# A change to a kernel

A Trainium2 kernel in raw Bass. Each change is traced through the code before it is run; then its result is given, and at the end why.

## The inputs

From the reference program:

~~~python
kernel_name = 'mk_adj_preln_d2_adj_r2_39f15f'
~~~

The reference program's inputs, by name, type and shape:

~~~text
x: float32 [32, 256, 512]
adj: float32 [256, 256]
L0_gnn_wq: float32 [256]
L0_gnn_wk: float32 [256]
L0_gnn_bm: float32 [256]
L1_gnn_W_lang: float32 [512, 512]
L1_gnn_W_grav: float32 [512, 512]
L1_gnn_W_V: float32 [512, 512]
L1_gnn_W_O: float32 [512, 512]
L1_gnn_gate_logit: float32 []
L1_gnn_log_sigma: float32 []
~~~

## The kernel

This version passes the check below. Parts that the changes do not touch are left out, as marked.

~~~python
import concourse.bass as bass
from concourse import mybir
from contextlib import ExitStack
def adjacency_two_layer_kernel(nc: bass.Bass, x, adj, adj_ext, bm, w_lang_t, w_grav_t, w_v, w_o_t,
                               gate_logit, log_sigma, out):
    fp32, fp32r = mybir.dt.float32, mybir.dt.float32r
    ALU = mybir.AluOpType
    ACT = mybir.ActivationFunctionType
    AX = mybir.AxisListType
    B, C, N = x.shape
    PAIRS = B // 2
    CB, NB = C // 128, N // 128
    LN_EPS, TINY = 1e-5, 1e-8
    SLOPE = 0.01
    CE = C + 2
    with ExitStack() as ctx:
        def sb(name, shape, dt=fp32):
            return ctx.enter_context(nc.sbuf_tensor(name, shape, dt))
        def sem(name):
            return ctx.enter_context(nc.semaphore(name))
        wl_hi, wl_lo = sb("wl_hi", [128, NB, N], fp32r), sb("wl_lo", [128, NB, N], fp32r)
        wg_hi, wg_lo = sb("wg_hi", [128, NB, N], fp32r), sb("wg_lo", [128, NB, N], fp32r)
# ... lines 23 to 39 left out
        rz_row = sb("rz_row", [128, N])
        x1 = sb("x1", [128, 2, CB, N])
        keep = sb("keep", [128, 2, CB, N])
        h2 = sb("h2", [128, 2, CB, N])
# ... lines 44 to 46 left out
        g_l = sb("g_l", [128, 2, CB, C])
# ... lines 48 to 74 left out
        bank = [ctx.enter_context(nc.psum_tensor(f"bank{j}", [128, 512], fp32)) for j in range(8)]
        ae_f = h2[:, 0, :, 0:CE]
        L0_BANK, SUM_BANK, L1_BANK = bank[0:2], bank[2:4], bank[4:8]
        HT_BANK = [L1_BANK[j] for j in (0, 1, 2, 3)]
        ZL_BANK = [L1_BANK[j] for j in (0, 1, 0, 1)]
        KT_BANK = [L1_BANK[j] for j in (2, 3)]
        V_BANK = [L1_BANK[j] for j in (2, 3, 0, 3)]
        GL_BANK = [L1_BANK[j] for j in (1, 2)]
        ZG_BANK = [L1_BANK[j] for j in (3, 0, 1, 2)]
        GG_BANK = [L1_BANK[j] for j in (0, 1)]
        ROW_BANK = [L1_BANK[j] for j in (2, 3)]
# ... lines 86 to 130 left out
        s_v = sem("s_v")
        s_vhi, s_vlo = sem("s_vhi"), sem("s_vlo")
        s_gl, s_gg = sem("s_gl"), sem("s_gg")
        s_glc, s_ggc = sem("s_glc"), sem("s_ggc")
        s_sql, s_sqg = sem("s_sql"), sem("s_sqg")
# ... lines 136 to 153 left out
        def run(eng, step):
            step(-1, False, False, True, True)
            step(0, False, True, True, True)
            with eng.Fori(1, PAIRS - 2) as i:
                step(i, True, True, True, True)
            step(PAIRS - 2, True, True, True, False)
            step(PAIRS - 1, True, True, False, False)
            step(PAIRS, True, False, False, False)
# ... lines 162 to 164 left out
        def _(sp):
            def load(p, b):
                sp.dma_start(x_in[:, b], x_v[bass.ds(2 * p + b, 1)].rearrange("b p t n -> p (b t) n")
                             ).then_inc(s_xin[b], 16)
            def store(i, b):
                sp.wait_ge(s_out, 4 * i + 2 * b + 2)
                sp.dma_start(out_v[bass.ds(2 * i + b, 1)].rearrange("b p t n -> p (b t) n"), keep[:, b]
                             ).then_inc(s_stored[b], 16)
# ... lines 173 to 179 left out
            sp.dma_start(keep[:].rearrange("p b t n -> p (b t) n"),
                         w_v.rearrange("(t p) n -> p t n", p=128)).then_inc(s_w[0], 16)
            sp.dma_start(x1[:].rearrange("p b t n -> p (b t) n"),
                         w_o_t.rearrange("(t p) n -> p t n", p=128)).then_inc(s_w[1], 16)
            sp.dma_start(p_f[:], w_lang_t.rearrange("(t p) n -> p t n", p=128)).then_inc(s_w[2], 16)
# ... lines 185 to 187 left out
            def step(i, late, l1, l0, ahead):
                p = i + 1
                for b in range(2):
                    if late:
                        store(i - 1, b)
                    if ahead:
                        sp.wait_ge(s_x1, 2 * p + b + 1)
                        load(p + 1, b)
# ... lines 196 to 209 left out
            def norm_scale(layer, p, b):
                n = 2 * p + b + 1
                j = 2 * layer + b
                pool.wait_ge(s_var[layer], n)
                pool.tensor_tensor(rstd[:, j], var[:, j], minus_half[:], ALU.pow).then_inc(s_rstd[layer], 1)
                pool.wait_ge(s_rstd[layer], n)
                pool.tensor_tensor(nmr[:, j], nmean[:, j], rstd[:, j], ALU.mult).then_inc(s_nmr[layer], 1)
            def h_low(p, b):
                pool.wait_ge(s_hhi, 2 * p + b + 1)
                pool.wait_ge(s_ha, 8 * p + 4 * b)
                pool.tensor_tensor(h_lo[:], h[:], h_hi[:].bitcast(fp32), ALU.subtract).then_inc(s_hlo, 1)
            def p_total(p, b):
                n = 6 * p + 3 * b
                pool.wait_ge(s_pf, 8 * p + 4 * b + 2)
                pool.wait_ge(s_tt, 2 * p + b)
                pool.tensor_tensor(p_sum[:], p_f[:, 0], p_f[:, 1], ALU.add).then_inc(s_part, 1)
                for j in range(2, NB):
                    pool.wait_ge(s_pf, 8 * p + 4 * b + j + 1)
                    pool.wait_ge(s_part, n + j - 1)
                    pool.tensor_tensor(p_sum[:], p_sum[:], p_f[:, j], ALU.add).then_inc(s_part, 1)
            def mask_scaled(i, b):
                pool.wait_ge(s_rows, 2 * i + b + 1)
                for t in range(CB):
                    last = pool.tensor_tensor(k_f[:, b, t], adjz[:, t], rows[:, b, 0], ALU.mult)
                last.then_inc(s_mrn, 1)
            def inverse_norm(i, b):
                pool.wait_ge(s_sqlm, 2 * i + b + 1)
                pool.tensor_tensor(r_norm[:, b], sq_lm[:, b], minus_half[:], ALU.pow).then_inc(s_rn, 1)
            def step(i, late, l1, l0, ahead):
                p = i + 1
                if late:
                    mask_scaled(i - 1, 0)
                    mask_scaled(i - 1, 1)
                if l0:
                    p_total(p, 0)
                    norm_scale(0, p, 1)
                    h_low(p, 1)
                    norm_scale(1, p, 0)
                if l1:
                    inverse_norm(i, 0)
                    inverse_norm(i, 1)
                if l0:
                    p_total(p, 1)
                if ahead:
                    norm_scale(0, p + 1, 0)
                    h_low(p + 1, 0)
                if l0:
                    norm_scale(1, p, 1)
# ... lines 258 to 261 left out
        def _(act):
            def copy(o, i):
                return act.activation(o, i, ACT.Copy)
# ... lines 265 to 268 left out
            def h_make(p, b):
                n = 2 * p + b
                act.wait_ge(s_xin[b], 16 * p + 16)
                act.wait_ge(s_nmr[0], n + 1)
                act.wait_ge(s_hlo, n)
                for t in range(CB):
                    last = act.activation(h[:, t], x_in[:, b, t], ACT.Relu, scale=rstd[:, b, t:t + 1],
                                          bias=nmr[:, b, t:t + 1])
                last.then_inc(s_h, 1)
                act.wait_ge(s_h, n + 1)
                act.wait_ge(s_ha, 8 * p + 4 * b)
                copy(h_hi[:], h[:]).then_inc(s_hhi, 1)
            def ha_high(p, b):
                act.wait_ge(s_num, 4 * p + 2 * b)
                for j in range(NB):
                    act.wait_ge(s_hab, 8 * p + 4 * b + j + 1)
                    copy(ha_hi[:, j], hab[:, j % 2]).then_inc(s_hahi, 1)
            def columns(p, b):
                act.wait_ge(s_arg, 2 * p + b + 1)
                act.activation(col_v[:, b], k_pos[:, b], ACT.Exp, scale=SLOPE - 1.0)
                act.activation(col_a[:, b], q_less[:, b], ACT.Exp)
                act.activation(col_b[:, b], q_less[:, b], ACT.Exp, scale=SLOPE).then_inc(s_cols, 1)
            def v_rows(p, b):
                act.wait_ge(s_vt, 2 * p + b + 1)
                act.wait_ge(s_pf, 8 * p + 4 * b)
                copy(v_row[:], L0_BANK[1][:]).then_inc(s_vrow, 1)
            def p_high(p, b):
                act.wait_ge(s_num, 4 * p + 2 * b)
                for j in range(NB):
                    act.wait_ge(s_pf, 8 * p + 4 * b + j + 1)
                    copy(p_hi[:, j], p_f[:, j]).then_inc(s_phi, 1)
            def rz_rows(p, b):
                act.wait_ge(s_rzt, 2 * p + b + 1)
                act.wait_ge(s_y, 4 * p + 2 * b)
                copy(rz_row[:], L0_BANK[1][:]).then_inc(s_rz, 1)
            def h2_make(p, b):
                act.wait_ge(s_nmr[1], 2 * p + b + 1)
                act.wait_ge(s_x1, 2 * p + b + 1)
                act.wait_ge(s_ht, 4 * p)
                for t in range(CB):
                    last = act.activation(h2[:, b, t], x1[:, b, t], ACT.Relu, scale=rstd[:, 2 + b, t:t + 1],
                                          bias=nmr[:, 2 + b, t:t + 1])
                last.then_inc(s_h2, 1)
            def ht_high(i):
                for f in range(2 * CB):
                    act.wait_ge(s_ht, 4 * i + f + 1)
                    act.wait_ge(s_v, 4 * i)
                    act.wait_ge(s_zg, 4 * i)
                    copy(ht_hi[:, :, f * 128:(f + 1) * 128],
                         HT_BANK[f][:].rearrange("p (t n) -> p t n", t=NB)).then_inc(s_hthi, 1)
            def z_high(i, kind, e, s_z, psum):
                act.wait_ge(s_z, 4 * i + e + 1)
                if kind == 0:
                    act.wait_ge(s_gg, 2 * i)
                else:
                    act.wait_ge(s_gl, 2 * i + 2)
                copy(z_hi[:, e], psum[:]).then_inc(s_zhi, 1)
            def v_high(i, f, late):
                act.wait_ge(s_v, 4 * i + f + 1)
                if late:
                    act.wait_ge(s_kv, 4 * i - 2 + f // 2 * 2)
                copy(v_hi[:, f], V_BANK[f][:]).then_inc(s_vhi, 1)
            def gram_copy(i, b, g, psum, s_g, s_copied):
                act.wait_ge(s_g, 2 * i + b + 1)
                act.wait_ge(s_k, 4 * i)
                copy(g[:, b].rearrange("p t n -> p (t n)"), psum[:]).then_inc(s_copied, 1)
            def kt_high(i, b):
                act.wait_ge(s_kt, 2 * i + b + 1)
                act.wait_ge(s_kv, 4 * i)
                copy(kt_hi[:, b].rearrange("p t n -> p (t n)"), KT_BANK[b][:]).then_inc(s_kthi, 1)
            def row_copy(i, b):
                act.wait_ge(s_bc, 2 * i + b + 1)
                act.wait_ge(s_mrn, 2 * i)
                act.wait_ge(s_dist, 2 * i)
                copy(rows[:, b].rearrange("p t n -> p (t n)"), ROW_BANK[b][:]).then_inc(s_rows, 1)
            def exponentials(i, b):
                act.wait_ge(s_dist, 2 * i + b + 1)
                act.wait_ge(s_csq, 2 * i + b + 1)
                act.wait_ge(s_gate, 7)
                for t in range(CB):
                    act.activation(g_g[:, b, t], g_g[:, b, t], ACT.Exp, scale=sig[:, 4:5],
                                   bias=c_sq[:, b, t:t + 1]).then_inc(s_exp, 1)
            def keep_copy(i, b):
                act.wait_ge(s_x1, 2 * i + b + 1)
                act.wait_ge(s_stored[b], 16 * i)
                copy(keep[:, b], x1[:, b]).then_inc(s_keep, 1)
            def step(i, late, l1, l0, ahead):
                p = i + 1
                if l0:
                    ha_high(p, 0)
                if late:
                    exponentials(i - 1, 0)
                if l1:
                    ht_high(i)
                    z_high(i, 0, 0, s_zl, ZL_BANK[0])
                if l0:
                    columns(p, 0)
                if late:
                    exponentials(i - 1, 1)
                if l1:
                    z_high(i, 0, 1, s_zl, ZL_BANK[1])
                if l0:
                    v_rows(p, 0)
                if l1:
                    z_high(i, 0, 2, s_zl, ZL_BANK[2])
                if late:
                    kt_high(i - 1, 0)
                if l0:
                    p_high(p, 0)
                if l1:
                    z_high(i, 0, 3, s_zl, ZL_BANK[3])
                if l0:
                    h_make(p, 1)
                if late:
                    kt_high(i - 1, 1)
                if l1:
                    keep_copy(i, 0)
                    v_high(i, 0, late)
                if l0:
                    rz_rows(p, 0)
                if l1:
                    v_high(i, 1, late)
                if l0:
                    ha_high(p, 1)
                if l1:
                    v_high(i, 2, late)
                if l0:
                    h2_make(p, 0)
                if l1:
                    gram_copy(i, 0, g_l, GL_BANK[0], s_gl, s_glc)
                if l0:
                    columns(p, 1)
                if l1:
                    gram_copy(i, 1, g_l, GL_BANK[1], s_gl, s_glc)
                if l0:
                    v_rows(p, 1)
                if l1:
                    z_high(i, 1, 0, s_zg, ZG_BANK[0])
                if l0:
                    p_high(p, 1)
                if l1:
                    z_high(i, 1, 1, s_zg, ZG_BANK[1])
                    keep_copy(i, 1)
                if ahead:
                    h_make(p + 1, 0)
                if l1:
                    z_high(i, 1, 2, s_zg, ZG_BANK[2])
                if l0:
                    rz_rows(p, 1)
                if l1:
                    z_high(i, 1, 3, s_zg, ZG_BANK[3])
                    v_high(i, 3, late)
                if l0:
                    h2_make(p, 1)
                if l1:
                    gram_copy(i, 0, g_g, GG_BANK[0], s_gg, s_ggc)
                    gram_copy(i, 1, g_g, GG_BANK[1], s_gg, s_ggc)
                    row_copy(i, 0)
                    row_copy(i, 1)
            h_make(0, 0)
            act.wait_ge(s_w[0], 16)
            copy(z_hi[:], keep[:].rearrange("p b t n -> p (b t) n")).then_inc(s_chi, 1)
            act.wait_ge(s_w[1], 16)
            copy(v_hi[:], x1[:].rearrange("p b t n -> p (b t) n")).then_inc(s_chi, 1)
            act.wait_ge(s_w[2], 16)
            copy(wl_hi[:], p_f[:]).then_inc(s_chi, 1)
            act.wait_ge(s_w[3], 16)
            copy(wg_hi[:], keep[:].rearrange("p b t n -> p (b t) n")).then_inc(s_chi, 1)
            for d in range(NB):
                act.wait_ge(s_wov, d + 1)
                copy(wov_hi[:, d], L1_BANK[d][:]).then_inc(s_chi, 1)
            run(act, step)
        @block.tensor
        def _(pe):
            def three(o, a_hi, a_lo, b_hi, b_lo, first, last):
                pe.matmul(o, a_hi, b_hi, start=first, stop=False)
                pe.matmul(o, a_hi, b_lo, start=False, stop=False)
                return pe.matmul(o, a_lo, b_hi, start=False, stop=last)
            def column_to_row(o, col):
                return pe.transpose(o, col.to_broadcast([128, 128]), ident[:])
            def adj_h(p, b):
                pe.wait_ge(s_hlo, 2 * p + b + 1)
                pe.wait_ge(s_hhi, 2 * p + b + 1)
                for j in range(NB):
                    if j == 0:
                        pe.wait_ge(s_zsum, 2 * p + b)
                    elif j == 1:
                        pe.wait_ge(s_rz, 2 * p + b)
                    else:
                        pe.wait_ge(s_hab, 8 * p + 4 * b + j - 1)
                        pe.wait_ge(s_qk, 8 * p + 4 * b + j - 1)
                    for t in range(CB):
                        m = slice(j * 128, (j + 1) * 128)
                        mm = three(L0_BANK[j % 2][:, 0:CE], h_hi[:, t, m], h_lo[:, t, m],
                                   ae_hi[:, t], ae_lo[:, t], t == 0, t == CB - 1)
                    mm.then_inc(s_ha, 1)
            def q_row(p, b):
                pe.wait_ge(s_qtop, 2 * p + b + 1)
                column_to_row(L0_BANK[0][:, 0:128], q_top[:, b:b + 1]).then_inc(s_qt, 1)
            def v_to_row(p, b):
                pe.wait_ge(s_cols, 2 * p + b + 1)
                for j in range(NB):
                    mm = column_to_row(L0_BANK[1][:, j * 128:(j + 1) * 128], col_v[:, b, j:j + 1])
                mm.then_inc(s_vt, 1)
            def attend(i, p, b, late):
                if late:
                    pe.wait_ge(s_out, 4 * i - 2 + 2 * b)
                elif b:
                    pe.wait_ge(s_y, 4 * p + 2)
                for o in range(CB):
                    for j in range(NB):
                        if o == 0:
                            pe.wait_ge(s_phi, 8 * p + 4 * b + j + 1)
                            pe.wait_ge(s_plo, 8 * p + 4 * b + j + 1)
                            pe.wait_ge(s_halo, 8 * p + 4 * b + j + 1)
                        m = slice(o * 128, (o + 1) * 128)
                        mm = three(SUM_BANK[o][:], ha_hi[:, j, m], ha_lo[:, j, m],
                                   p_hi[:, j], p_lo[:, j], j == 0, j == NB - 1)
                    mm.then_inc(s_num, 1)
                pe.wait_ge(s_part, 6 * p + 3 * b + 3)
                pe.wait_ge(s_qmax, 2 * p + b + 1)
                for j in range(NB):
                    mm = pe.transpose(L0_BANK[0][:, j * 128:(j + 1) * 128], p_sum[:, j * 128:(j + 1) * 128], ident[:])
                mm.then_inc(s_tt, 1)
            def rz_to_row(p, b):
                pe.wait_ge(s_zinv, 2 * p + b + 1)
                pe.wait_ge(s_vrow, 2 * p + b + 1)
                for j in range(NB):
                    mm = column_to_row(L0_BANK[1][:, j * 128:(j + 1) * 128], z_inv[:, b, j:j + 1])
                mm.then_inc(s_rzt, 1)
            def h2_transpose(i):
                for f in range(2 * CB):
                    b, t = divmod(f, CB)
                    pe.wait_ge(s_h2, 2 * i + b + 1)
                    pe.wait_ge(s_ggc if f < 2 else s_rows, 2 * i)
                    for d in range(NB):
                        mm = pe.transpose(HT_BANK[f][:, d * 128:(d + 1) * 128],
                                          h2[:, b, t, d * 128:(d + 1) * 128], ident[:])
                    mm.then_inc(s_ht, 1)
            def z_block(e, hi, lo, psum, s_z):
                m = slice(e * 128, (e + 1) * 128)
                for d in range(NB):
                    mm = three(psum[:], hi[:, d, m], lo[:, d, m], ht_hi[:, d], ht_lo[:, d], d == 0, d == NB - 1)
                mm.then_inc(s_z, 1)
            def v_block(f):
                m = slice(f * 128, (f + 1) * 128)
                for d in range(NB):
                    mm = three(V_BANK[f][:], ht_hi[:, d, m], ht_lo[:, d, m], wov_hi[:, d], wov_lo[:, d],
                               d == 0, d == NB - 1)
                mm.then_inc(s_v, 1)
            def gram(b, psum, s_g):
                for t in range(CB):
                    o = psum[:, t * C:(t + 1) * C]
                    m = slice(b * C + t * 128, b * C + (t + 1) * 128)
                    n = slice(b * C, (b + 1) * C)
                    for e in range(NB):
                        mm = three(o, z_hi[:, e, m], z_lo[:, e, m], z_hi[:, e, n], z_lo[:, e, n],
                                   e == 0, e == NB - 1)
                mm.then_inc(s_g, 1)
            def rows_of(i, b):
                pe.wait_ge(s_rn, 2 * i + b + 1)
                pe.wait_ge(s_sqg, 4 * i + 2 * b + 2)
                for t in range(CB):
                    column_to_row(ROW_BANK[b][:, t * 128:(t + 1) * 128], r_norm[:, b, t:t + 1])
                    mm = column_to_row(ROW_BANK[b][:, C + t * 128:C + (t + 1) * 128], sq_g[:, b, t:t + 1])
                mm.then_inc(s_bc, 1)
            def k_transpose(i, b):
                pe.wait_ge(s_k, 4 * i + 2 * b + 2)
                for mb in range(CB):
                    for t in range(CB):
                        mm = pe.transpose(KT_BANK[b][:, mb * C + t * 128:mb * C + (t + 1) * 128],
                                          k_f[:, b, t, mb * 128:(mb + 1) * 128], ident[:])
                mm.then_inc(s_kt, 1)
            def mix(i, b, y):
                pe.wait_ge(s_y, y)
                pe.wait_ge(s_ktlo, 2 * i + b + 1)
                pe.wait_ge(s_vlo, 4 * i + 4)
                for t in range(CB):
                    for mb in range(CB):
                        n = slice(t * 128, (t + 1) * 128)
                        mm = three(SUM_BANK[t][:], kt_hi[:, b, mb, n], kt_lo[:, b, mb, n],
                                   v_hi[:, 2 * b + mb], v_lo[:, 2 * b + mb], mb == 0, mb == CB - 1)
                    mm.then_inc(s_kv, 1)
            def step(i, late, l1, l0, ahead):
                p = i + 1
                if l0:
                    adj_h(p, 0)
                if l1:
                    h2_transpose(i)
                    pe.wait_ge(s_htlo, 4 * i + 4)
                    z_block(0, wl_hi, wl_lo, ZL_BANK[0], s_zl)
                if l0:
                    q_row(p, 0)
                if l1:
                    z_block(1, wl_hi, wl_lo, ZL_BANK[1], s_zl)
                if l0:
                    v_to_row(p, 0)
                if l1:
                    pe.wait_ge(s_zlo, 8 * i + 1)
                    z_block(2, wl_hi, wl_lo, ZL_BANK[2], s_zl)
                if late:
                    k_transpose(i - 1, 0)
                if l1:
                    pe.wait_ge(s_zlo, 8 * i + 2)
                    z_block(3, wl_hi, wl_lo, ZL_BANK[3], s_zl)
                if late:
                    mix(i - 1, 0, 4 * i + 4 if l1 else 4 * PAIRS)
                    k_transpose(i - 1, 1)
                if l0:
                    attend(i, p, 0, late)
                if l1:
                    if late:
                        pe.wait_ge(s_ktlo, 2 * i - 1)
                    v_block(0)
                if l0:
                    rz_to_row(p, 0)
                if l1:
                    if late:
                        pe.wait_ge(s_ktlo, 2 * i)
                    v_block(1)
                if late:
                    if not l0:
                        pe.wait_ge(s_out, 4 * i - 2)
                    mix(i - 1, 1, 4 * p + 2 if l0 else 4 * PAIRS)
                if l0:
                    adj_h(p, 1)
                if l1:
                    pe.wait_ge(s_zlo, 8 * i + 3)
                    v_block(2)
                if l0:
                    q_row(p, 1)
                if l1:
                    pe.wait_ge(s_zlo, 8 * i + 4)
                    gram(0, GL_BANK[0], s_gl)
                if l0:
                    v_to_row(p, 1)
                if l1:
                    pe.wait_ge(s_vlo, 4 * i + 1)
                    gram(1, GL_BANK[1], s_gl)
                    pe.wait_ge(s_vlo, 4 * i + 2)
                    z_block(0, wg_hi, wg_lo, ZG_BANK[0], s_zg)
                    pe.wait_ge(s_vlo, 4 * i + 3)
                    z_block(1, wg_hi, wg_lo, ZG_BANK[1], s_zg)
                if l0:
                    attend(i, p, 1, late)
                if l1:
                    pe.wait_ge(s_glc, 2 * i + 1)
                    z_block(2, wg_hi, wg_lo, ZG_BANK[2], s_zg)
                if l0:
                    rz_to_row(p, 1)
                if l1:
                    pe.wait_ge(s_glc, 2 * i + 2)
                    z_block(3, wg_hi, wg_lo, ZG_BANK[3], s_zg)
                    pe.wait_ge(s_zlo, 8 * i + 5)
                    v_block(3)
                    pe.wait_ge(s_zlo, 8 * i + 8)
                    gram(0, GG_BANK[0], s_gg)
                    gram(1, GG_BANK[1], s_gg)
                    rows_of(i, 0)
                    pe.wait_ge(s_vlo, 4 * i + 4)
                    rows_of(i, 1)
            pe.wait_ge(s_ident, 2)
            pe.wait_ge(s_ae, 2)
            pe.wait_ge(s_chi, 2)
            pe.wait_ge(s_clo, 2)
            for d in range(NB):
                m = slice(d * 128, (d + 1) * 128)
                for k in range(NB):
                    mm = three(L1_BANK[d][:], z_hi[:, k, m], z_lo[:, k, m], v_hi[:, k], v_lo[:, k],
                               k == 0, k == NB - 1)
                mm.then_inc(s_wov, 1)
            run(pe, step)
        @block.vector
        def _(dve):
            def minus_hi(o, f, hi):
                return dve.tensor_tensor(o, f, hi.bitcast(fp32), ALU.subtract)
            def stats(layer, src, p, b):
                n, j = 2 * p + b, 2 * layer + b
                if layer == 0:
                    dve.wait_ge(s_xin[b], 16 * p + 16)
                    if not isinstance(p, int) or p > 0:
                        dve.wait_ge(s_h, 2 * p + b - 1)
                else:
                    dve.wait_ge(s_x1, n + 1)
                    dve.wait_ge(s_h2, 2 * p)
                for t in range(CB):
                    dve.bn_stats(bn[:, j, t], src[:, b, t]).then_inc(s_bn[layer], 1)
                dve.wait_ge(s_bn[layer], 2 * n + 2)
                dve.tensor_tensor(mv[:, j, 0], bn[:, j, :, 1], bn[:, j, :, 4], ALU.add)
                dve.tensor_tensor(mv[:, j, 1], bn[:, j, :, 1], bn[:, j, :, 4], ALU.subtract)
                dve.tensor_tensor(mv[:, j, 2], bn[:, j, :, 2], bn[:, j, :, 5], ALU.add).then_inc(s_mv[layer], 1)
                dve.wait_ge(s_mv[layer], 2 * n + 1)
                dve.tensor_scalar(nmean[:, j], mv[:, j, 0], -0.5, None, ALU.mult)
                dve.scalar_tensor_tensor(out=mv[:, j, 3], in0=mv[:, j, 1], scalar=0.25, in1=mv[:, j, 1],
                                         op0=ALU.mult, op1=ALU.mult)
                dve.tensor_scalar(mv[:, j, 4], mv[:, j, 2], 1.0 / N, LN_EPS, ALU.mult, ALU.add
                                  ).then_inc(s_mv[layer], 1)
                dve.wait_ge(s_mv[layer], 2 * n + 2)
                dve.tensor_tensor(var[:, j], mv[:, j, 3], mv[:, j, 4], ALU.add).then_inc(s_var[layer], 1)
            def ha_drain(p, b):
                def low(j):
                    n = 8 * p + 4 * b + j + 1
                    dve.wait_ge(s_hahi, n)
                    minus_hi(ha_lo[:, j], hab[:, j % 2], ha_hi[:, j]).then_inc(s_halo, 1)
                for j in range(NB):
                    n = 8 * p + 4 * b + j + 1
                    dve.wait_ge(s_ha, n)
                    if j >= 2:
                        dve.wait_ge(s_halo, n - 2)
                    dve.tensor_tensor(hab[:, j % 2], L0_BANK[j % 2][:, 0:C], bm_rows[:], ALU.add).then_inc(s_hab, 1)
                    dve.tensor_copy(qk[:, b, j], L0_BANK[j % 2][:, C:CE]).then_inc(s_qk, 1)
                    if j >= 1:
                        low(j - 1)
                low(NB - 1)
                dve.wait_ge(s_qk, 8 * p + 4 * b + 4)
                dve.tensor_reduce(q_top[:, b:b + 1], qk[:, b, :, 0], AX.X, ALU.max).then_inc(s_qtop, 1)
            def arguments(p, b):
                n = 2 * p + b + 1
                dve.wait_ge(s_qt, n)
                dve.tensor_reduce(q_max[:, b:b + 1], L0_BANK[0][:, 0:128], AX.X, ALU.max).then_inc(s_qmax, 1)
                dve.wait_ge(s_qmax, n)
                dve.tensor_scalar(q_less[:, b], qk[:, b, :, 0], q_max[:, b:b + 1], None, ALU.subtract)
                dve.tensor_scalar(k_pos[:, b], qk[:, b, :, 1], q_max[:, b:b + 1], 0.0, ALU.add, ALU.max
                                  ).then_inc(s_arg, 1)
            def p_make(p, b):
                dve.wait_ge(s_vrow, 2 * p + b + 1)
                dve.wait_ge(s_phi, 8 * p + 4 * b)
                dve.wait_ge(s_plo, 8 * p + 4 * b)
                dve.wait_ge(s_part, 6 * p + 3 * b)
                for j in range(NB):
                    dve.tensor_scalar(p_f[:, j], v_row[:], col_b[:, b, j:j + 1], col_a[:, b, j:j + 1],
                                      ALU.mult, ALU.max).then_inc(s_pf, 1)
            def p_low(p, b):
                dve.wait_ge(s_num, 4 * p + 2 * b)
                for j in range(NB):
                    dve.wait_ge(s_phi, 8 * p + 4 * b + j + 1)
                    minus_hi(p_lo[:, j], p_f[:, j], p_hi[:, j]).then_inc(s_plo, 1)
            def z_column(p, b):
                n = 2 * p + b + 1
                dve.wait_ge(s_tt, n)
                dve.tensor_reduce(z_sum[:, b], L0_BANK[0][:].rearrange("p (t n) -> p t n", t=NB), AX.X, ALU.add
                                  ).then_inc(s_zsum, 1)
                dve.wait_ge(s_zsum, n)
                dve.reciprocal(z_inv[:, b], z_sum[:, b]).then_inc(s_zinv, 1)
            def residual(p, b, l1):
                n = 2 * p + b
                dve.wait_ge(s_rz, n + 1)
                if l1:
                    dve.wait_ge(s_keep, n - 1)
                for o in range(CB):
                    dve.wait_ge(s_num, 2 * n + o + 1)
                    dve.scalar_tensor_tensor(out=x1[:, b, o], in0=SUM_BANK[o][:], scalar=0.0, in1=rz_row[:],
                                             op0=ALU.max, op1=ALU.mult).then_inc(s_y, 1)
                dve.wait_ge(s_y, 2 * n + 2)
                dve.tensor_tensor(x1[:, b], x1[:, b], x_in[:, b], ALU.add).then_inc(s_x1, 1)
            def ht_low(i):
                for f in range(2 * CB):
                    dve.wait_ge(s_hthi, 4 * i + f + 1)
                    m = slice(f * 128, (f + 1) * 128)
                    minus_hi(ht_lo[:, :, m], HT_BANK[f][:].rearrange("p (t n) -> p t n", t=NB),
                             ht_hi[:, :, m]).then_inc(s_htlo, 1)
            def z_low(i, kind, e, psum):
                dve.wait_ge(s_zhi, 8 * i + 4 * kind + e + 1)
                minus_hi(z_lo[:, e], psum[:], z_hi[:, e]).then_inc(s_zlo, 1)
            def v_low(i, f):
                dve.wait_ge(s_vhi, 4 * i + f + 1)
                minus_hi(v_lo[:, f], V_BANK[f][:], v_hi[:, f]).then_inc(s_vlo, 1)
            def diagonal(i, b, g, s_copied, sq, s_sq, first):
                dve.wait_ge(s_copied, 2 * i + b + 1)
                for t in range(CB):
                    n = 4 * i + 2 * b + t
                    dve.wait_ge(s_sq, n)
                    if first is not None and b == 0 and t == 0:
                        dve.wait_ge(*first)
                    dve.scalar_tensor_tensor(out=junk[:], in0=g[:, b, t, t * 128:(t + 1) * 128], scalar=1.0,
                                             in1=ident[:], op0=ALU.mult, op1=ALU.mult,
                                             accum_out=sq[:, b, t:t + 1]).then_inc(s_sq, 1)
            def guard(i, b):
                dve.wait_ge(s_sql, 4 * i + 2 * b + 2)
                dve.tensor_scalar(sq_lm[:, b], sq_l[:, b], TINY * TINY, None, ALU.max).then_inc(s_sqlm, 1)
            def kernels_raw(i, b):
                dve.wait_ge(s_mrn, 2 * i + b + 1)
                for t in range(CB):
                    dve.scalar_tensor_tensor(out=k_f[:, b, t], in0=g_l[:, b, t], scalar=0.0, in1=k_f[:, b, t],
                                             op0=ALU.max, op1=ALU.mult,
                                             accum_out=deg[:, b, 0, t:t + 1]).then_inc(s_kl, 1)
            def distances(i, b):
                dve.wait_ge(s_rows, 2 * i + b + 1)
                dve.wait_ge(s_sqg, 4 * i + 2 * b + 2)
                for t in range(CB):
                    last = dve.scalar_tensor_tensor(out=g_g[:, b, t], in0=g_g[:, b, t], scalar=-2.0,
                                                    in1=rows[:, b, 1], op0=ALU.mult, op1=ALU.add)
                last.then_inc(s_dist, 1)
                dve.tensor_scalar(c_sq[:, b], sq_g[:, b], sig[:, 4:5], None, ALU.mult).then_inc(s_csq, 1)
            def kernels(i, b):
                n = 4 * i + 2 * b
                for t in range(CB):
                    dve.wait_ge(s_exp, n + t + 1)
                    dve.scalar_tensor_tensor(out=g_g[:, b, t], in0=g_g[:, b, t], scalar=1.0, in1=adjz[:, t],
                                             op0=ALU.min, op1=ALU.mult,
                                             accum_out=deg[:, b, 1, t:t + 1]).then_inc(s_kg, 1)
                dve.wait_ge(s_kl, n + 2)
                dve.wait_ge(s_kg, n + 2)
                dve.tensor_tensor(deg2[:, b, 0], deg[:, b, 0], r_norm[:, b], ALU.mult)
                dve.tensor_copy(deg2[:, b, 1], deg[:, b, 1]).then_inc(s_deg, 1)
                dve.wait_ge(s_deg, 6 * i + 3 * b + 1)
                dve.tensor_scalar(deg3[:, b], deg2[:, b], TINY, None, ALU.max).then_inc(s_deg, 1)
                dve.wait_ge(s_deg, 6 * i + 3 * b + 2)
                dve.reciprocal(deg_inv[:, b], deg3[:, b]).then_inc(s_deg, 1)
                dve.wait_ge(s_deg, 6 * i + 3 * b + 3)
                dve.scalar_tensor_tensor(out=coef[:, b, 0], in0=deg_inv[:, b, 0], scalar=gate[:, 3:4],
                                         in1=r_norm[:, b], op0=ALU.mult, op1=ALU.mult)
                dve.tensor_scalar(coef[:, b, 1], deg_inv[:, b, 1], gate[:, 4:5], None, ALU.mult
                                  ).then_inc(s_coef, 1)
                dve.wait_ge(s_coef, 2 * i + b + 1)
                for t in range(CB):
                    dve.tensor_scalar(k_f[:, b, t], k_f[:, b, t], coef[:, b, 0, t:t + 1], None, ALU.mult
                                      ).then_inc(s_ks, 1)
                for t in range(CB):
                    dve.wait_ge(s_ks, n + t + 1)
                    dve.scalar_tensor_tensor(out=k_f[:, b, t], in0=g_g[:, b, t], scalar=coef[:, b, 1, t:t + 1],
                                             in1=k_f[:, b, t], op0=ALU.mult, op1=ALU.add).then_inc(s_k, 1)
            def kt_low(i, b):
                dve.wait_ge(s_kthi, 2 * i + b + 1)
                minus_hi(kt_lo[:, b].rearrange("p t n -> p (t n)"), KT_BANK[b][:],
                         kt_hi[:, b].rearrange("p t n -> p (t n)")).then_inc(s_ktlo, 1)
            def output(i, b):
                dve.wait_ge(s_keep, 2 * i + b + 1)
                for t in range(CB):
                    dve.wait_ge(s_kv, 4 * i + 2 * b + t + 1)
                    dve.tensor_tensor(keep[:, b, t], SUM_BANK[t][:], keep[:, b, t], ALU.add).then_inc(s_out, 1)
            def step(i, late, l1, l0, ahead):
                p = i + 1
                if l0:
                    ha_drain(p, 0)
                if late:
                    distances(i - 1, 0)
                    kernels_raw(i - 1, 0)
                if l1:
                    ht_low(i)
                if late:
                    kernels(i - 1, 0)
                if l1:
                    z_low(i, 0, 0, ZL_BANK[0])
                if l0:
                    arguments(p, 0)
                if late:
                    distances(i - 1, 1)
                    kernels_raw(i - 1, 1)
                if l1:
                    z_low(i, 0, 1, ZL_BANK[1])
                if l0:
                    p_make(p, 0)
                if l1:
                    z_low(i, 0, 2, ZL_BANK[2])
                if late:
                    kt_low(i - 1, 0)
                if l0:
                    p_low(p, 0)
                if l1:
                    z_low(i, 0, 3, ZL_BANK[3])
                if late:
                    kernels(i - 1, 1)
                if l0:
                    stats(0, x_in, p, 1)
                if late:
                    output(i - 1, 0)
                    kt_low(i - 1, 1)
                if l0:
                    z_column(p, 0)
                if l1:
                    v_low(i, 0)
                if l0:
                    residual(p, 0, l1)
                if l1:
                    v_low(i, 1)
                if late:
                    output(i - 1, 1)
                if l0:
                    ha_drain(p, 1)
                if l1:
                    v_low(i, 2)
                if l0:
                    stats(1, x1, p, 0)
                if l1:
                    diagonal(i, 0, g_l, s_glc, sq_l, s_sql, (s_sqg, 4 * i))
                    guard(i, 0)
                if l0:
                    arguments(p, 1)
                if l1:
                    diagonal(i, 1, g_l, s_glc, sq_l, s_sql, None)
                    guard(i, 1)
                    z_low(i, 1, 0, ZG_BANK[0])
                if l0:
                    p_make(p, 1)
                if ahead:
                    stats(0, x_in, p + 1, 0)
                if l1:
                    z_low(i, 1, 1, ZG_BANK[1])
                if l0:
                    p_low(p, 1)
                if l1:
                    z_low(i, 1, 2, ZG_BANK[2])
                if l0:
                    z_column(p, 1)
                    residual(p, 1, l1)
                if l1:
                    z_low(i, 1, 3, ZG_BANK[3])
                    v_low(i, 3)
                if l0:
                    stats(1, x1, p, 1)
                if l1:
                    diagonal(i, 0, g_g, s_ggc, sq_g, s_sqg, (s_sql, 4 * i + 4))
                    diagonal(i, 1, g_g, s_ggc, sq_g, s_sqg, None)
            stats(0, x_in, 0, 0)
            dve.wait_ge(s_ae, 1)
            minus_hi(ae_lo[:], ae_f, ae_hi[:]).then_inc(s_ae, 1)
            dve.wait_ge(s_gate_act, 2)
            dve.tensor_scalar(gate[:, 2:3], gate[:, 1:2], 1.0, None, ALU.add).then_inc(s_gate, 1)
            dve.tensor_scalar(sig[:, 2:3], sig[:, 1:2], sig[:, 1:2], 2.0, ALU.mult, ALU.mult).then_inc(s_gate, 1)
            dve.wait_ge(s_gate, 2)
            dve.reciprocal(gate[:, 3:4], gate[:, 2:3]).then_inc(s_gate, 1)
            dve.reciprocal(sig[:, 3:4], sig[:, 2:3]).then_inc(s_gate, 1)
            dve.wait_ge(s_gate, 4)
            dve.tensor_scalar(gate[:, 4:5], gate[:, 3:4], -1.0, 1.0, ALU.mult, ALU.add).then_inc(s_gate, 1)
            dve.tensor_scalar(sig[:, 4:5], sig[:, 3:4], -1.0, None, ALU.mult).then_inc(s_gate, 1)
            dve.wait_ge(s_gate, 6)
            dve.wait_ge(s_adjz, 1)
            dve.tensor_copy(gate[:, 5:6], gate[:, 4:5]).then_inc(s_gate, 1)
            dve.wait_ge(s_chi, 1)
            minus_hi(z_lo[:], keep[:].rearrange("p b t n -> p (b t) n"), z_hi[:]).then_inc(s_clo, 1)
            dve.wait_ge(s_chi, 2)
            minus_hi(v_lo[:], x1[:].rearrange("p b t n -> p (b t) n"), v_hi[:]).then_inc(s_clo, 1)
            dve.wait_ge(s_chi, 3)
            minus_hi(wl_lo[:], p_f[:], wl_hi[:]).then_inc(s_clo, 1)
            dve.wait_ge(s_chi, 4)
            minus_hi(wg_lo[:], keep[:].rearrange("p b t n -> p (b t) n"), wg_hi[:]).then_inc(s_clo, 1)
            for d in range(NB):
                dve.wait_ge(s_chi, 5 + d)
                minus_hi(wov_lo[:, d], L1_BANK[d][:], wov_hi[:, d]).then_inc(s_clo, 1)
            run(dve, step)
def kernel(x, adj, L0_gnn_wq, L0_gnn_wk, L0_gnn_bm, L1_gnn_W_lang, L1_gnn_W_grav, L1_gnn_W_V, L1_gnn_W_O,
           L1_gnn_gate_logit, L1_gnn_log_sigma):
    import numpy as np
    import concourse.bacc as bacc
    from concourse.bass_utils import run_bass_kernel_spmd
    arrays = {
        "x": np.ascontiguousarray(x),
        "adj": np.ascontiguousarray(adj),
        "adj_ext": np.concatenate([np.asarray(adj).T, np.asarray(L0_gnn_wq)[:, None],
                                   np.asarray(L0_gnn_wk)[:, None]], axis=1),
        "bm": np.ascontiguousarray(L0_gnn_bm),
        "w_lang_t": np.ascontiguousarray(np.asarray(L1_gnn_W_lang).T),
        "w_grav_t": np.ascontiguousarray(np.asarray(L1_gnn_W_grav).T),
        "w_v": np.ascontiguousarray(L1_gnn_W_V),
        "w_o_t": np.ascontiguousarray(np.asarray(L1_gnn_W_O).T),
        "gate_logit": np.ascontiguousarray(L1_gnn_gate_logit).reshape(1, 1),
        "log_sigma": np.ascontiguousarray(L1_gnn_log_sigma).reshape(1, 1),
    }
    nc = bacc.Bacc("TRN2", target_bir_lowering=False, num_devices=1, dynamic_dma_scratch_size=1024)
    args = [nc.dram_tensor(f"{n}_dram", a.shape, mybir.dt.from_np(a.dtype), kind="ExternalInput").ap()
            for n, a in arrays.items()]
    out = nc.dram_tensor("out_dram", x.shape, mybir.dt.from_np(np.dtype("float32")), kind="ExternalOutput").ap()
    adjacency_two_layer_kernel(nc, *args, out)
# ... lines 933 to 935 left out
~~~

## The check

Each version is built for the chip and then run in the instruction-level simulator with its race detector on. The run must end, and the outputs must be finite and agree with the reference within bounds. A version can fail by a data race, a semaphore race, a deadlock, NaN or inf, wrong values, a read of memory that it has not written, or a refusal by the build. The simulator fills memory that was never written with NaN and refuses most reads of bytes that still belong to an earlier tile.

## Change 1, to the kernel above

~~~diff
--- before.py
+++ after.py
@@ -354,12 +354,16 @@
                 copy(keep[:, b], x1[:, b]).then_inc(s_keep, 1)
             def step(i, late, l1, l0, ahead):
                 p = i + 1
+                if late:
+                    row_copy(i - 1, 0)
+                    row_copy(i - 1, 1)
+                if l1:
+                    ht_high(i)
                 if l0:
                     ha_high(p, 0)
                 if late:
                     exponentials(i - 1, 0)
                 if l1:
-                    ht_high(i)
                     z_high(i, 0, 0, s_zl, ZL_BANK[0])
                 if l0:
                     columns(p, 0)
@@ -377,13 +381,13 @@
                     p_high(p, 0)
                 if l1:
                     z_high(i, 0, 3, s_zl, ZL_BANK[3])
+                    v_high(i, 0, late)
                 if l0:
                     h_make(p, 1)
                 if late:
                     kt_high(i - 1, 1)
                 if l1:
                     keep_copy(i, 0)
-                    v_high(i, 0, late)
                 if l0:
                     rz_rows(p, 0)
                 if l1:
@@ -393,11 +397,11 @@
                 if l1:
                     v_high(i, 2, late)
                 if l0:
+                    columns(p, 1)
+                if l1:
+                    gram_copy(i, 0, g_l, GL_BANK[0], s_gl, s_glc)
+                if l0:
                     h2_make(p, 0)
-                if l1:
-                    gram_copy(i, 0, g_l, GL_BANK[0], s_gl, s_glc)
-                if l0:
-                    columns(p, 1)
                 if l1:
                     gram_copy(i, 1, g_l, GL_BANK[1], s_gl, s_glc)
                 if l0:
@@ -423,8 +427,6 @@
                 if l1:
                     gram_copy(i, 0, g_g, GG_BANK[0], s_gg, s_ggc)
                     gram_copy(i, 1, g_g, GG_BANK[1], s_gg, s_ggc)
-                    row_copy(i, 0)
-                    row_copy(i, 1)
             h_make(0, 0)
             act.wait_ge(s_w[0], 16)
             copy(z_hi[:], keep[:].rearrange("p b t n -> p (b t) n")).then_inc(s_chi, 1)
@@ -528,6 +530,7 @@
             def rows_of(i, b):
                 pe.wait_ge(s_rn, 2 * i + b + 1)
                 pe.wait_ge(s_sqg, 4 * i + 2 * b + 2)
+                pe.wait_ge(s_vlo, 4 * i + 4)
                 for t in range(CB):
                     column_to_row(ROW_BANK[b][:, t * 128:(t + 1) * 128], r_norm[:, b, t:t + 1])
                     mm = column_to_row(ROW_BANK[b][:, C + t * 128:C + (t + 1) * 128], sq_g[:, b, t:t + 1])
@@ -551,10 +554,14 @@
                     mm.then_inc(s_kv, 1)
             def step(i, late, l1, l0, ahead):
                 p = i + 1
+                if late:
+                    rows_of(i - 1, 0)
+                    rows_of(i - 1, 1)
+                if l1:
+                    h2_transpose(i)
                 if l0:
                     adj_h(p, 0)
                 if l1:
-                    h2_transpose(i)
                     pe.wait_ge(s_htlo, 4 * i + 4)
                     z_block(0, wl_hi, wl_lo, ZL_BANK[0], s_zl)
                 if l0:
@@ -573,14 +580,15 @@
                     z_block(3, wl_hi, wl_lo, ZL_BANK[3], s_zl)
                 if late:
                     mix(i - 1, 0, 4 * i + 4 if l1 else 4 * PAIRS)
-                    k_transpose(i - 1, 1)
-                if l0:
-                    attend(i, p, 0, late)
                 if l1:
                     if late:
                         pe.wait_ge(s_ktlo, 2 * i - 1)
                     v_block(0)
                 if l0:
+                    attend(i, p, 0, late)
+                if late:
+                    k_transpose(i - 1, 1)
+                if l0:
                     rz_to_row(p, 0)
                 if l1:
                     if late:
@@ -600,11 +608,11 @@
                 if l1:
                     pe.wait_ge(s_zlo, 8 * i + 4)
                     gram(0, GL_BANK[0], s_gl)
-                if l0:
-                    v_to_row(p, 1)
-                if l1:
                     pe.wait_ge(s_vlo, 4 * i + 1)
                     gram(1, GL_BANK[1], s_gl)
+                if l0:
+                    v_to_row(p, 1)
+                if l1:
                     pe.wait_ge(s_vlo, 4 * i + 2)
                     z_block(0, wg_hi, wg_lo, ZG_BANK[0], s_zg)
                     pe.wait_ge(s_vlo, 4 * i + 3)
@@ -624,9 +632,6 @@
                     pe.wait_ge(s_zlo, 8 * i + 8)
                     gram(0, GG_BANK[0], s_gg)
                     gram(1, GG_BANK[1], s_gg)
-                    rows_of(i, 0)
-                    pe.wait_ge(s_vlo, 4 * i + 4)
-                    rows_of(i, 1)
             pe.wait_ge(s_ident, 2)
             pe.wait_ge(s_ae, 2)
             pe.wait_ge(s_chi, 2)
@@ -799,14 +804,14 @@
                     dve.tensor_tensor(keep[:, b, t], SUM_BANK[t][:], keep[:, b, t], ALU.add).then_inc(s_out, 1)
             def step(i, late, l1, l0, ahead):
                 p = i + 1
+                if l1:
+                    ht_low(i)
+                if late:
+                    distances(i - 1, 0)
                 if l0:
                     ha_drain(p, 0)
                 if late:
-                    distances(i - 1, 0)
                     kernels_raw(i - 1, 0)
-                if l1:
-                    ht_low(i)
-                if late:
                     kernels(i - 1, 0)
                 if l1:
                     z_low(i, 0, 0, ZL_BANK[0])
@@ -829,16 +834,15 @@
                     z_low(i, 0, 3, ZL_BANK[3])
                 if late:
                     kernels(i - 1, 1)
+                    output(i - 1, 0)
+                if l1:
+                    v_low(i, 0)
                 if l0:
                     stats(0, x_in, p, 1)
-                if late:
-                    output(i - 1, 0)
+                    z_column(p, 0)
+                if late:
                     kt_low(i - 1, 1)
                 if l0:
-                    z_column(p, 0)
-                if l1:
-                    v_low(i, 0)
-                if l0:
                     residual(p, 0, l1)
                 if l1:
                     v_low(i, 1)
@@ -849,28 +853,28 @@
                 if l1:
                     v_low(i, 2)
                 if l0:
-                    stats(1, x1, p, 0)
+                    arguments(p, 1)
                 if l1:
                     diagonal(i, 0, g_l, s_glc, sq_l, s_sql, (s_sqg, 4 * i))
                     guard(i, 0)
                 if l0:
-                    arguments(p, 1)
+                    stats(1, x1, p, 0)
                 if l1:
                     diagonal(i, 1, g_l, s_glc, sq_l, s_sql, None)
                     guard(i, 1)
                     z_low(i, 1, 0, ZG_BANK[0])
                 if l0:
                     p_make(p, 1)
+                    p_low(p, 1)
+                if l1:
+                    z_low(i, 1, 1, ZG_BANK[1])
                 if ahead:
                     stats(0, x_in, p + 1, 0)
-                if l1:
-                    z_low(i, 1, 1, ZG_BANK[1])
-                if l0:
-                    p_low(p, 1)
+                if l0:
+                    z_column(p, 1)
                 if l1:
                     z_low(i, 1, 2, ZG_BANK[2])
                 if l0:
-                    z_column(p, 1)
                     residual(p, 1, l1)
                 if l1:
                     z_low(i, 1, 3, ZG_BANK[3])
~~~

### Trace

1. Hunks in order.
 - Act `step`: `row_copy` pair moves from the end of step i to the start of step i+1 (as `i - 1`); `ht_high(i)` goes before `ha_high(p, 0)`. Touches rows, L1 banks 0-3, ht_hi.
 - Act: `v_high(i, 0)` before `h_make(p, 1)`; `columns(p, 1)` and `gram_copy(i, 0, g_l)` before `h2_make(p, 0)`.
 - PE `rows_of`: gains `s_vlo >= 4*i + 4`; the pair moves to the next step, followed by `h2_transpose(i)`, then `adj_h(p, 0)`.
 - PE: `v_block(0)` before `attend(p, 0)`, `k_transpose(i - 1, 1)` after it; `gram(1, GL)` before `v_to_row(p, 1)`.
 - DVE: `ht_low`, `distances(i-1, 0)` first; `output(i-1, 0)` and `v_low(i, 0)` before `stats(0, p, 1)`; `kt_low(i-1, 1)` after `z_column(p, 0)`; `arguments(p, 1)` and `stats(1, p, 0)` swap; `p_low(p, 1)`, `z_low(1, 1)`, `z_column(p, 1)` shift.

2. Row values across the step boundary. Does every trip still make the row counts? `run` has late False at -1 and 0, True from 1 to PAIRS. Step 1 runs `rows_of(0, 0..1)`, making s_bc 1, 2; step i makes 2i-1, 2i; step PAIRS makes 2·PAIRS. `row_copy` has the same trips. Every pair is covered once. At step i, `rows_of(i-1, b)` waits s_rn 2i-1+b (Pool `inverse_norm` in step i-1), s_sqg 4i-2+2b (last DVE diagonals of step i-1) and s_vlo 4i (`v_low(i-1, 3)`, before those diagonals). None depends on step i.

3. Banks L1[2], L1[3] at the boundary. Rows overwrite ZG_BANK[3] = L1[2] and V_BANK[3] = L1[3]. The first was drained before `s_zlo >= 8*i + 8` on the PE; the second by the new s_vlo wait. Could `h2_transpose` hit a row bank while ACT reads it? It waits `s_ggc if f < 2 else s_rows` at 2i: f = 0, 1 use L1[0], L1[1], the GG banks, whose copies end at s_ggc 2i; f = 2, 3 need s_rows 2i, exactly `row_copy(i-1, 1)`. ACT issues those copies first and they wait only s_bc, s_mrn 2i-2, s_dist 2i-2. So no conflict and no cycle.

4. Transposed data. `ht_high(i)` waits s_ht, s_v 4i and s_zg 4i, all old readers of ht_hi, produced in step i-1. `ht_low` waits each s_hthi, so its ht_lo overwrite follows those too. PE then waits s_htlo 4i+4 before any z_block, so ZL banks and later KT banks are free. s_h2 2i+2 comes from `h2_make(p, 1)` of step i-1. For i = 0 the thresholds s_ggc 0 and s_rows 0 pass and h2 is pair 0.

5. Does the start of the step circle? PE: rows, h2 transposes, adj_h. ACT: row copies, ht_high, ha_high, exponentials. DVE: ht_low, distances 0, ha_drain, kernels. Pool: masks. `adj_h` needs s_hab and s_qk from ha_drain, which follows `distances` (needing s_rows only). `ha_high` needs s_hab; DVE's low parts need s_hahi; exponentials come after and need s_dist, already issued; `kernels_raw` needs s_mrn. All edges point forward. Overwritten state: rows waits s_mrn and s_dist; k_f is written by Pool after s_rows, behind PE's earlier `k_transpose(i-2)`.

6. `v_block(0)` before attention. It writes L1[2] after `s_ktlo >= 2*i - 1`, which is `kt_low(i-1, 0)`, so KT_BANK[0] is empty. `v_high(i, 0, late)` waits s_kv 4i-2, both increments of `mix(i-1, 0)`, which reads v_hi[:, 0:2]; v_lo follows through s_vhi. Mix waits s_y 4i+4, both residuals of pair i in step i-1. DVE issues `output(i-1, 0)` before `v_low(i, 0)`, and output needs s_kv 4i-2, already queued on PE ahead of v_block.

7. Can attention starve? It waits s_out 4i-2, produced by `output(i-1, 0)`, now ahead of `stats`. It also needs s_phi, s_plo, s_part and s_qmax; all producers precede in their streams. Then `k_transpose(i-1, 1)` waits s_k 4i from `kernels(i-1, 1)`, ahead of that output. ACT: `v_high(0)`, `h_make(p, 1)` (DVE stats after v_low 0, then Pool), `kt_high(i-1, 1)`, `keep_copy(i, 0)` (s_stored 16i follows output), `rz_rows`. DVE: `z_column` needs s_tt from attend, before `kt_low`. PE's rz_to_row needs s_zinv; v_block(1) needs s_ktlo 2i. Forward again. SUM_BANK passes mix 0, output, attend, residual (s_y 4p+2), mix 1.

8. Second half. `arguments(p, 1)` needs q_row; ACT's columns need s_arg; `gram(0)` needs s_zlo 8i+4, L1[1] having been drained. Its copy precedes `h2_make(p, 0)`, so DVE's `diagonal(i, 0)` before `stats(1, p, 0)` does not wait on h2_make. Pool's `norm_scale(1, p, 0)` precedes `inverse_norm(i, 0)`, and guard 0 simply waits longer to be used. `gram(1)` writes L1[2] after s_vlo 4i+1.

9. `p_low(p, 1)` directly after `p_make(p, 1)` needs s_phi. ACT reaches p_high after h2_make(p, 0), gram copy 1, v_rows and z_high(1, 0), all fed by earlier DVE work and by PE's blocks ahead of attend(p, 1). `z_column(p, 1)` needs s_tt from attend(p, 1), ahead of z_block(2, wg); that needs Pool's `p_total(p, 1)`, which follows both guards. `stats(0, p+1, 0)` needs a load gated by s_x1 2p+1 and a store gated by s_out 4i-2; both are earlier. ACT's `h_make(p+1, 0)` then precedes z_high(1, 2).

10. Edge trips. Step -1 has no l1 or late items; its ACT order is columns(0, 1), h2_make(0, 0), v_rows(0, 1), fed by arguments and then stats. Step PAIRS-1 lacks l0: PE runs mix 0, v_block(0), k_transpose 1, v_block(1), then waits s_out 4i-2. DVE gives output 0, v_low 0, kt_low 1. In step PAIRS, KT banks reuse row banks, but s_k follows s_rows.

11. Same-engine neighbours on DVE. The Trainium skill's Vector page says the pipeline drain does not make a same-engine read-after-write safe. New adjacencies are covered: `distances` waits s_sqg 4i-2+2b for sq_g and for the g_g readers; `kernels` waits s_kl, s_kg; `p_low` is behind s_pf through s_phi; arguments 1 reads qk behind s_qt. sq_g and r_norm rewrites in step i follow PE's row reads through the later gram and s_glc.

12. Forecast. No fault found; no operand or space changes. Riskiest is the row-bank hand-over to h2_transpose, closed by `pe.wait_ge(s_ggc if f < 2 else s_rows, 2 * i)` with the s_vlo wait in rows_of. A pass is expected; a missed ordering seen only by the race detector is the remaining risk.

Verdict before the run: it passes the check (chance of passing: 88 in 100).

### Result

The version passed the check.

## Why change 1 passed

A near version deadlocked:

~~~text
DeadlockException: Deadlock detected!
simulate(): machine quiescent with 8 timeline(s) still parked — deadlock:
  Core 0: DVE waits for ACT, ACT waits for PL, PL waits for DVE.
  The program has branches, so an instruction said to be still to come may never run.
  Core 0: DVE is stuck at I-3672 (TensorTensor, kernel.py:650): s_vhi (Sem165) is 0 and must be >= 1. ACT I-589 (Activation, kernel.py:264) would add 1, but comes 5 instructions after I-582, where ACT is stuck; 15 more instructions would add to it.
[cut]
~~~

From that version to this one:

~~~diff
--- before.py
+++ after.py
@@ -382,8 +382,7 @@
                 if l1:
                     z_high(i, 0, 3, s_zl, ZL_BANK[3])
+                    v_high(i, 0, late)
                 if l0:
                     h_make(p, 1)
-                if l1:
-                    v_high(i, 0, late)
                 if late:
                     kt_high(i - 1, 1)
~~~

The riskiest point is the new DVE order: `v_low(i, 0)` now stands before `stats(0, x_in, p, 1)`. The line that keeps it sound is `v_high(i, 0, late)`, placed on ACT before `h_make(p, 1)`.

The near version left it after `h_make(p, 1)`, and its run shows the resulting circle. The message says s_vhi "is 0 and must be >= 1": that is `dve.wait_ge(s_vhi, 4 * i + f + 1)` with i = 0, f = 0. ACT would add 1 at I-589, but is stuck at I-582, waiting for Pool, likely at `act.wait_ge(s_nmr[0], n + 1)` in `h_make`. Pool's `norm_scale(0, p, 1)` waits s_var from the DVE `stats` that stands behind the blocked `v_low`.

With `v_high` first, ACT needs only s_v (and s_kv when late). On PE `v_block(0)` precedes `attend`, and `output(i - 1, 0)` precedes `v_low`, so DVE goes on to `stats`.

In the kernel before the change, `stats(0, x_in, p, 1)` stood before `v_low(i, 0)`, so the same ACT order was harmless there. The deciding rule, in-order streams whose waits must not form a cycle, comes from the code and the message.

On a chip. No chip run of this version is shown, and a pass in the simulator leaves that open.

The trace in hindsight. Step 7 decided it: "`h_make(p, 1)` (DVE stats after v_low 0, then Pool)", with `v_high(0)` listed ahead.

Two steps hold false words. Step 4 has "all old readers of ht_hi, produced in step i-1": only s_v and s_zg count old readers, while s_ht reaches 4i+f+1 through `h2_transpose(i)`, issued in step i. Step 5 has "(needing s_rows only)": `distances(i-1, 0)` also waits s_sqg 4i-2, met by DVE's own earlier diagonal. Neither alters the order found.

The pass settles, for the simulator, the doubts about the row-bank hand-over and starvation.

To carry over. When blocks are reordered on one in-order engine, such as a low-part subtraction moved ahead of statistics, check that the engine feeding the moved block does not first wait, even through a third engine, on what now stands behind it.
